# A change to a kernel

A Trainium2 kernel in raw Bass. Each change is traced through the code before it is run; then its result is given, and at the end why.

## The inputs

From the reference program:

~~~python
kernel_name = 'mk_flamingo_gated_d2_seqx_r8_60c9e1'
~~~

The reference program's inputs, by name, type and shape:

~~~text
x: float32 [8, 128, 512]
ctx_4096: float32 [8, 128, 512]
mask_SxS2_bk0: bool [128, 128]
g_xattn: float32 [2]
g_ffn: float32 [2]
L0_xattn_Wq: float32 [512, 4096]
L0_xattn_Wk: float32 [512, 512]
L0_xattn_Wv: float32 [512, 512]
L0_xattn_Wo: float32 [4096, 512]
L0_ffn_gate_w: float32 [512, 8]
L0_ffn_up_w: float32 [512, 1024]
L0_ffn_down_w: float32 [1024, 512]
L0_ffn_fc1_w: float32 [512, 256]
L0_ffn_fc2_w: float32 [256, 512]
L0_ffn_expert_w: float32 [256, 256]
L0_ffn_ln_gamma: float32 [512]
L0_ffn_ln_beta: float32 [512]
L1_xattn_w_q: float32 [512, 512]
L1_xattn_w_k: float32 [128, 512]
L1_xattn_w_v: float32 [128, 512]
L1_xattn_w_out: float32 [512, 512]
L1_ffn_gate_w: float32 [8, 512]
L1_ffn_gate_b: float32 [8]
L1_ffn_expert_w: float32 [8, 512, 512]
L1_ffn_expert_b: float32 [8, 512]
~~~

## The kernel

This version passes the check below. Parts that the changes do not touch are left out, as marked.

~~~python
from contextlib import ExitStack
import concourse.bass as bass
from concourse import mybir
ALU = mybir.AluOpType
ACT = mybir.ActivationFunctionType
F32 = mybir.dt.float32
F32R = mybir.dt.float32r
U8 = mybir.dt.uint8
U32 = mybir.dt.uint32
I32 = mybir.dt.int32
AX_X = mybir.AxisListType.X
P = 128
B = 8
D = 512
KT = D // P
HALF = 4
LN_EPS = 1e-5
KVH = 4
GROUP = 8
QUAD = 4
NQUAD = KVH * GROUP // QUAD
STEPS = NQUAD * B
KEYS = 2 * P
# ... lines 24 to 27 left out
HT1 = P // D1
M1 = H1 // HT1
SHARE1 = H1 // G1
UNITS1 = B * G1
SCALE1 = float(D1) ** -0.5
MASKED = -3.0e38
NE = 8
TILES = B + NE - 1
CHOICE = 6
INT = 1024
LAT = 256
IT = INT // P
LT = LAT // P
def program(nc, x, ctxT, mask, g_xattn, g_ffn, Wq, Wk, Wv, Wo, gate0, up_w, down_w, fc1_w, fc2_w,
            latent_w, ln_gamma, ln_beta, wqT, wkT, wvT, woutT, gate1T, gate1_b, expertT, expert_b, out):
    ctx = ExitStack()
    with ctx:
        def sb(name, shape, dt=F32):
            return ctx.enter_context(nc.sbuf_tensor(name, shape, dt))
        def sem(name):
            return ctx.enter_context(nc.semaphore(name))
        PS = ctx.enter_context(nc.psum_tensor("PS", [P, 8, 512], F32))
        bank = [PS[:, k, :] for k in range(8)]
        X = sb("X", [P, B, D])
# ... lines 52 to 93 left out
        END = (NE + 1) * 4096
        arena = sb("arena", [P, END], F32R)
        arena_end = sb("arena_end", [P, 1024 + P + 2 * KT * NE], F32R)
        late = sb("late", [P, 2048])
        def region(at, words):
            return arena[:, at:at + words] if at < END else arena_end[:, at - END:at - END + words]
        HT = region(0, 8192).rearrange("p (s k t) -> p s k t", s=2, k=KT)
        RA, RB, RC, RD, RE = 8192, 16384, 24576, 32768, 37888
        Wk_r = region(RB, 4096).rearrange("p (s k n) -> p s k n", s=2, k=KT)
        Wv_r = region(RB + 4096, 4096).rearrange("p (s k n) -> p s k n", s=2, k=KT)
        CT = region(RC, 8192).rearrange("p (s k t) -> p s k t", s=2, k=KT)
        wk1_r = region(RA + 4096, 1024).rearrange("p (s k n) -> p s k n", s=2, k=KT)
        wv1_r = region(RA + 5120, 1024).rearrange("p (s k n) -> p s k n", s=2, k=KT)
        stage = region(RD, 4096).rearrange("p (j s n) -> p j s n", j=4, s=2)
        Wq_r = region(RA, 8192).rearrange("p (j s k n) -> p j s k n", j=2, s=2, k=KT)
        Wo_r = region(RB, 8192).rearrange("p (j s h n) -> p j s h n", j=2, s=2, h=QUAD)
        qT = region(RC, 8192).rearrange("p (j s h t) -> p j s h t", j=2, s=2, h=QUAD)
        Kb = region(RD, 1024).rearrange("p (j s t) -> p j s t", j=2, s=2)
        Vb = region(RD + 1024, 1024).rearrange("p (j s k n) -> p j s k n", j=2, s=2, k=2)
        PT = region(RD + 2048, 2048).rearrange("p (s k n) -> p s k n", s=2, k=2)
        OT = region(RD + 4096, 1024).rearrange("p (s n) -> p s n", s=2)
        up_r = region(RA, 8192).rearrange("p (s k n) -> p s k n", s=2, k=KT)
        down_r = region(RB, 8192).rearrange("p (s k n) -> p s k n", s=2, k=IT)
        actT = region(RC, 8192).rearrange("p (s k t) -> p s k t", s=2, k=IT)
        xlT = region(RC, 2048).rearrange("p (s k t) -> p s k t", s=2, k=LT)
# ... lines 119 to 124 left out
        KB = region(RB, 8192).rearrange("p (m s h t) -> p m s h t", m=M1, s=2, h=HT1)
        qT1 = region(RC, 8192).rearrange("p (f s m t) -> p f s m t", f=2, s=2, m=M1)
        OT1 = region(RD, 2048).rearrange("p (j s k t) -> p j s k t", j=2, s=2, k=KT)
        maskr = region(RD + 2048, 512)
# ... lines 129 to 132 left out
        XST = region(0, 2048).rearrange("p (j s k t) -> p j s k t", j=2, s=2, k=KT)
        ys = late.rearrange("p (j n) -> p j n", j=4)
        onehT = region(2048, B * P)[0:NE, :]
        ebias_r = region(RD + 4096, 1024).rearrange("p (s n) -> p s n", s=2)[0:NE]
        zeros = region(RD + 4096, 512).bitcast(F32)
        ebias = V1.rearrange("p b g d -> p (b g d)")[0:NE, 0:D]
        table = late[:, 1024:1536]
        before = table[:, 0:P]
        ones = table[:, P:2 * P]
        starts = table[:, 256:264]
        earlier = table[:, 264:328].rearrange("p (e f) -> p e f", e=NE)
        iota_tiles = table[:, 328:328 + TILES]
        tiles_of = table[:, 416:424]
        first_of = table[:, 424:432]
        slotf = table[:, 432:440]
        blockf = table[:, 440:440 + TILES]
        routing = late[:, 1536:1536 + P]
        gwords = 2 * KT * NE
        gw = region(RE, gwords).rearrange("p (s k n) -> p s k n", s=2, k=KT)
        identr = region(RE + gwords, P)
        def gate_wide(k):
            at = [RE + part * KT * NE + k * NE for part in range(2)]
            return region(at[0], P), region(at[1], P)
        Kscr = nc.dram_tensor("Kscr", [KVH, B, P, 2, KEYS], F32).ap()
        Vscr = nc.dram_tensor("Vscr", [KVH, B, P, 2, 2, P], F32).ap()
        Xscr = nc.dram_tensor("Xscr", [TILES * P, D], F32).ap()
        Yscr = nc.dram_tensor("Yscr", [TILES * P, D], F32).ap()
# ... lines 160 to 205 left out
        eb_loaded = sem("eb_loaded")
        eb_hi = sem("eb_hi")
# ... lines 208 to 227 left out
        mask_made = sem("mask_made")
        kb_zero = sem("kb_zero")
        kb_loaded = [sem(f"kb_loaded{m}") for m in range(M1)]
        q1_mm = sem("q1_mm")
        q1_hi = sem("q1_hi")
# ... lines 233 to 246 left out
        y1_acc = sem("y1_acc")
        tables_made = sem("tables_made")
        xscr_zero = sem("xscr_zero")
        ex_lo = sem("ex_lo")
        g1_rank = sem("g1_rank")
# ... lines 252 to 272 left out
        def kv_jobs(part):
            out = []
            for half in range(2):
                out += [("K", part, h, half) for h in range(KVH)]
                out += [("V", part, half * HALF + b) for b in range(HALF)]
            return out
        JOBS = kv_jobs(0) + [("k1", 0), ("k1", 1), ("v1", 0), ("v1", 1), ("v1t", 0), ("v1t", 1)] + kv_jobs(1)
        HAS_LO = [j[0] in ("K", "V", "k1") for j in JOBS]
        LOS = [sum(HAS_LO[:n + 1]) for n in range(len(JOBS))]
        STORE = [sum(j[0] in "KV" for j in JOBS[:n]) for n in range(len(JOBS))]
        NCTX = 16
        NA = 16
        C_WQ0 = 2
        C_WO0 = C_WQ0 + KT
        C_STEP = C_WO0 + QUAD
        C_UP = C_STEP + STEPS - B
        C_FC = C_UP + 8
        C_DOWN = C_FC + 5
        C_WQ1 = C_DOWN + IT
        C_WOUT = C_WQ1 + KT
        C_EX = C_WOUT + KT
        C_POOL = C_EX + 7 * KT
        C_ALL = C_EX + NE * KT
        ORDER = [6, 5, 7, 2, 1, 3, 4, 0]
# ... lines 297 to 309 left out
        def raw_as(c, parts):
            return raw[:, c % 4, :].rearrange("p (k n) -> p k n", k=parts)
        def mlp_chunk(c):
# ... lines 313 to 323 left out
            if c < C_WQ1:
                k = c - C_DOWN
                return down_v[:, k, :], down_r[:, 0, k, :], down_r[:, 1, k, :], raw[:, c % 4, :]
            if c < C_WOUT:
                k = c - C_WQ1
                return wq1_v[:, k, :], wq1_r[:, 0, k, :], wq1_r[:, 1, k, :], raw[:, c % 4, :]
            k = c - C_WOUT
            return wout_v[:, k, :], wout_r[:, 0, k, :], wout_r[:, 1, k, :], raw[:, c % 4, :]
        def first_chunk(a):
            k, kind = a % 4, a // 4
            if a < 2 * KT:
                k, kind = a // 2, a % 2
            if kind == 0:
                return Wk_v[:, k, :], Wk_r[:, 0, k, :], Wk_r[:, 1, k, :]
            if kind == 2:
                return Wv_v[:, k, :], Wv_r[:, 0, k, :], Wv_r[:, 1, k, :]
            t = 0 if kind == 1 else 512
            return ctx_v[:, k, t:t + 512], CT[:, 0, k, t:t + 512], CT[:, 1, k, t:t + 512]
        def f32(ap):
            return ap.bitcast(F32)
        def product(pe, acc, w, m, first, last):
            pe.matmul(acc, w[0], m[0], start=first, stop=False)
            pe.matmul(acc, w[0], m[1], start=False, stop=False)
            return pe.matmul(acc, w[1], m[0], start=False, stop=last)
        def contract(pe, acc, pairs):
            for n, (w, m) in enumerate(pairs):
                mm = product(pe, acc, w, m, n == 0, n == len(pairs) - 1)
            return mm
        def hilo(buf, *at):
            return buf[(slice(None), 0) + at], buf[(slice(None), 1) + at]
        def steps_of(eng, step):
            for c in range(B):
                step(0, c)
            with eng.Fori(0, 3) as i:
                for c in range(B, B + 16):
                    step(i, c)
            for c in range(B, B + 10):
                step(3, c)
        def number(i, c):
            return 16 * i + c if isinstance(i, int) else None
        def step_chunk(c):
            k, at = c % B, (c // B + 1) % 2
            return hilo(Wq_r[:, at], k) if k < KT else hilo(Wo_r[:, at], k - KT)
        def lnbank(t):
            return bank[6 + t % 2] if t < 3 * B else bank[7]
        def expert_chunk(c):
            e, k = ORDER[(c - C_EX) // KT], (c - C_EX) % KT
            return ex_v[e, k], Ex[e][:, 0, k, :], Ex[e][:, 1, k, :]
        def expert_block_free(eng, c):
            e, k = ORDER[(c - C_EX) // KT], (c - C_EX) % KT
            if k == 0 and e == 1:
                eng.wait_ge(s1_mm, UNITS1)
            if k == 0 and e == 0:
                eng.wait_ge(y1_mm, B)
        A = slice(None)
        block = ctx.enter_context(nc.Block())
        @block.sync
        def _(sp):
            def load_first(a):
                if a >= 8:
                    sp.wait_ge(a_lo, a - 7)
                sp.dma_start(work[:, a % 8, :], first_chunk(a)[0]).then_inc(a_loaded[a % 8], 16)
            def load_raw(c, src, dst=None):
                if c >= 4:
                    sp.wait_ge(chunk_split, c - 3)
                sp.dma_start(raw[:, c % 4, :] if dst is None else dst, src).then_inc(raw_loaded[c % 4], 16)
            def load_late(c):
                src, _, _, dst = mlp_chunk(c)
                load_raw(c, src, dst)
            def load_x(b):
                sp.dma_start(X[:, b, :], x[b]).then_inc(x_loaded[b], 16)
            for a in range(8):
                load_first(a)
            load_x(0)
            load_x(1)
            for g, src in enumerate((g_xattn, g_ffn)):
                sp.dma_start(graw[:, 2 * g:2 * g + 2], src.rearrange("(a n) -> a n", a=1).broadcast_to([P, 2])
                             ).then_inc(small_loaded, 16)
            sp.dma_start(graww, gate0.rearrange("(k p) n -> p k n", p=P)).then_inc(small_loaded, 16)
            sp.dma_start(gw1[:, :, :], gate1T.rearrange("(k p) n -> p k n", p=P)).then_inc(small_loaded, 16)
            sp.dma_start(gb1[:, :], gate1_b.rearrange("(a n) -> a n", a=1).broadcast_to([P, NE])
                         ).then_inc(small_loaded, 16)
            sp.dma_start(mask8[:, :], mask).then_inc(small_loaded, 16)
            for a in range(8, 12):
                load_first(a)
            for b in range(2, B):
                load_x(b)
            for a in range(12, NA):
                load_first(a)
            load_raw(0, wkT.rearrange("(k p) n -> p k n", p=P), raw_as(0, KT))
            load_raw(1, wvT.rearrange("(k p) n -> p k n", p=P), raw_as(1, KT))
            for k in range(2):
                load_raw(C_WQ0 + k, Wq_v[k, :, 0:512])
            for n, job in enumerate(JOBS):
                if job[0] not in ("K", "V"):
                    continue
                s = STORE[n]
                sp.wait_ge(kv_lo, LOS[n])
                for part in range(2):
                    if job[0] == "K":
                        _, cl, h, half = job
                        dst = Kscr[h, half * HALF:(half + 1) * HALF, :, part, cl * P:(cl + 1) * P].rearrange("b p t -> p b t")
                        src = stage[:, s % 4, part, :].rearrange("p (b t) -> p b t", b=HALF)
                    else:
                        _, cl, b = job
                        dst = Vscr[:, b, :, part, cl, :].rearrange("h p n -> p h n")
                        src = stage[:, s % 4, part, :].rearrange("p (h n) -> p h n", h=KVH)
                    sp.dma_start(dst, f32(src)).then_inc(kv_stored[s % 4], 16)
                if s in (5, 6):
                    load_raw(C_WQ0 + s - 3, Wq_v[s - 3, :, 0:512])
            sp.dma_start(gam, ln_gamma.rearrange("(a n) -> a n", a=1).broadcast_to([P, D])).then_inc(gb_loaded, 16)
            sp.dma_start(bet, ln_beta.rearrange("(a n) -> a n", a=1).broadcast_to([P, D])).then_inc(gb_loaded, 16)
            for k in range(QUAD):
                load_raw(C_WO0 + k, Wo_v[k])
            def load_K(i, c):
                src = Kscr[bass.ds(i + c // 16, 1), c % B].rearrange("a p s t -> (a p) s t")
                sp.dma_start(f32(Kb[:, c % 2]), src).then_inc(k_loaded[c % 2], 16)
            def load_V(i, c):
                src = Vscr[bass.ds(i + c // 16, 1), c % B].rearrange("a p s k n -> (a p) s k n")
                sp.dma_start(f32(Vb[:, c % 2]), src).then_inc(v_loaded[c % 2], 16)
            def load_step_chunk(i, c):
                j1, k = c // B + 1, c % B
                if k < KT:
                    src = Wq_v[k, :, bass.ds(1024 * i + 512 * j1, 512)]
                else:
                    src = Wo_v[bass.ds(8 * i + QUAD * j1 + k - KT, 1)].rearrange("a p n -> (a p) n")
                sp.wait_ge(chunk_split, C_STEP + 16 * i + c - 3)
                sp.dma_start(raw[:, (C_STEP + c) % 4, :], src).then_inc(raw_loaded[(C_STEP + c) % 4], 16)
            for s in range(4):
                sp.wait_ge(kv_stored[s], 16 * 2 * 8)
            load_K(0, 0)
            def step(i, c):
                n = number(i, c)
                if n is None or n < STEPS:
                    if n is None or n >= 2:
                        sp.wait_ge(o_mm, 16 * i + c - 1)
                    load_V(i, c)
                if n is None or n + 1 < STEPS:
                    if n is None or n >= 1:
                        sp.wait_ge(s_mm, 2 * (16 * i + c))
                    load_K(i, c + 1)
                if n is None or n < STEPS - B:
                    load_step_chunk(i, c)
                elif n < STEPS:
                    load_late(C_UP + n - (STEPS - B))
            steps_of(sp, step)
            for c in range(C_UP + 8, C_EX):
                load_late(c)
            def load_expert(c):
                if c - 4 >= C_POOL:
                    sp.wait_ge(ex_lo, c - 3 - C_POOL)
                    sp.dma_start(raw[:, c % 4, :], expert_chunk(c)[0]).then_inc(raw_loaded[c % 4], 16)
                else:
                    load_raw(c, expert_chunk(c)[0])
            sp.wait_ge(kb_zero, 1)
            for u in range(B * M1):
                b, m = u // M1, u % M1
                if u >= M1:
                    sp.wait_ge(s1_mm, 2 * (u - M1) + 2)
                for h in range(HT1):
                    g = (m * HT1 + h) // (H1 // G1)
                    sp.dma_start(f32(KB[D1 * h:D1 * (h + 1), m, :, h, :]), f32(KT1[D1 * g:D1 * (g + 1), :, b * P:(b + 1) * P])
                                 ).then_inc(kb_loaded[m], 16)
                if u % 2 == 0 and u // 2 < TILES:
                    if u == 0:
                        sp.wait_ge(tables_made, 1)
                    sp.dma_start(Xscr[u // 2 * P:(u // 2 + 1) * P], zeros).then_inc(xscr_zero, 16)
                if u in (6, 13, 18, 23, 28):
                    for k in range(KT):
                        load_expert(C_EX + KT * (6, 13, 18, 23, 28).index(u) + k)
            for c in range(C_EX + 5 * KT, C_ALL):
                load_expert(c)
                if c == C_EX + 6 * KT:
                    sp.wait_ge(o1_mm, UNITS1)
                    sp.dma_start(ebias, expert_b).then_inc(eb_loaded, 16)
            def load_tile(j):
                sp.dma_start(xs_raw[:, j % 4, :], Xscr[j * P:(j + 1) * P]).then_inc(xs_loaded[j % 4], 16)
            sp.wait_ge(scattered, 16 * B)
            for j in range(4):
                load_tile(j)
            for j in range(TILES):
                if j + 4 < TILES:
                    sp.wait_ge(xs_T, j + 1)
                    load_tile(j + 4)
                sp.wait_ge(y_copied, j + 1)
                sp.dma_start(Yscr[j * P:(j + 1) * P], ys[:, j % 4, :]).then_inc(y_stored[j % 4], 16)
            for b in range(B):
                sp.wait_ge(e_acc, b + 1)
                sp.dma_start(out[b], X[:, b, :]).then_inc(out_stored, 16)
            sp.wait_ge(out_stored, 16 * B)
        @block.gpsimd
        def _(pool):
            made = [0]
            def link(ins):
                made[0] += 1
                ins.then_inc(consts_made, 1)
                pool.wait_ge(consts_made, made[0])
            link(pool.memset(ident[:, :], 0.0))
            link(pool.affine_select(out=ident[:, :], in_=ident[:, :], compare_op=ALU.not_equal, fill=1.0, base=0,
                                    pattern=[[-1, P]], channel_multiplier=1))
            link(pool.iota(iota8[:, :], pattern=[[1, NE]], base=0, channel_multiplier=0,
                           allow_small_or_imprecise_dtypes=True))
            link(pool.memset(mhalf[:, :], -0.5))
            link(pool.memset(V1[:, :, :, :], 1.0))
            def ln_power(t):
                b = t % B
                pool.wait_ge(ln_stat, t + 1)
                pool.tensor_tensor(rstd[:, b:b + 1], vareps[:, b:b + 1], mhalf[:, :], ALU.pow).then_inc(ln_rstd, 1)
            own = [0]
            def split(src, hi, lo):
                pool.tensor_copy(hi, src).then_inc(chunk_hi, 1)
                own[0] += 1
                pool.wait_ge(chunk_hi, own[0])
                pool.tensor_tensor(lo, src, f32(hi), ALU.subtract).then_inc(chunk_split, 1)
            def split_static(c, src, hi, lo):
                pool.wait_ge(raw_loaded[c % 4], 16 * (c // 4 + 1))
                split(src, hi, lo)
            def late_low(c):
                _, hi, lo, src = mlp_chunk(c)
                pool.wait_ge(late_hi, c - C_UP + 1)
                pool.tensor_tensor(lo, src, f32(hi), ALU.subtract).then_inc(chunk_split, 1)
            for t in range(4):
                ln_power(t)
            split_static(0, raw_as(0, KT), wk1_r[:, 0], wk1_r[:, 1])
            split_static(1, raw_as(1, KT), wv1_r[:, 0], wv1_r[:, 1])
            for t in range(4, B):
                ln_power(t)
            for k in range(KT):
                c = C_WQ0 + k
                split_static(c, raw[:, c % 4, :], Wq_r[:, 0, 0, k, :], Wq_r[:, 0, 1, k, :])
            pool.wait_ge(kv_mm, len(JOBS))
            for h in range(QUAD):
                c = C_WO0 + h
                split_static(c, raw[:, c % 4, :], Wo_r[:, 0, 0, h, :], Wo_r[:, 0, 1, h, :])
            def step(i, c):
                n = number(i, c)
                if n is not None and n >= STEPS - 5 and n - (STEPS - 5) < B:
                    ln_power(B + n - (STEPS - 5))
                if n is None or n < STEPS:
                    pr = prob[:, c % 2, :].rearrange("p (h t) -> p h t", h=QUAD)
                    pool.wait_ge(s_rcp, 16 * i + c + 1)
                    pool.tensor_tensor(pr, pr, rinv[:, c % 2, :].unsqueeze(2).broadcast_to([P, QUAD, KEYS]), ALU.mult
                                       ).then_inc(p_norm, 1)
                if n is None or n < STEPS - B:
                    hi, lo = step_chunk(c)
                    pool.wait_ge(step_hi, 16 * i + c + 1)
                    pool.tensor_tensor(lo, raw[:, (C_STEP + c) % 4, :], f32(hi), ALU.subtract).then_inc(chunk_split, 1)
                if n is not None and STEPS - 4 <= n < STEPS:
                    for k in range(2):
                        late_low(C_UP + 2 * (n - (STEPS - 4)) + k)
            steps_of(pool, step)
            ln_power(2 * B - 1)
            for c in range(C_FC, C_DOWN):
                late_low(c)
            def z_power(b):
                pool.wait_ge(z_stat, b + 1)
                pool.tensor_tensor(zrs[:, b:b + 1], zve[:, b:b + 1], mhalf[:, :], ALU.pow).then_inc(z_rstd, 1)
            for u in range(IT):
                late_low(C_DOWN + u)
            pool.wait_ge(gb_made, 2)
            pool.wait_ge(ln_row, 2 * B)
            for b in range(B):
                pool.tensor_tensor(X[:, b, :], X[:, b, :], bet, ALU.add).then_inc(xbeta, 1)
            for b in range(HALF):
                z_power(b)
                ln_power(2 * B + b)
            for k in range(KT):
                late_low(C_WQ1 + k)
            for b in range(HALF, B):
                z_power(b)
                ln_power(2 * B + b)
            pool.wait_ge(m_down, B)
            pool.memset(f32(region(RB, 8192)), 0.0).then_inc(kb_zero, 1)
            pool.memset(zeros, 0.0).then_inc(tables_made, 1)
            for k in range(KT):
                late_low(C_WOUT + k)
            pool.wait_ge(q1_mm, 2 * M1)
            def split_expert(c):
                split_static(c, raw[:, c % 4, :], *expert_chunk(c)[1:])
            for c in range(C_EX, C_EX + 2):
                split_expert(c)
            steps_made = [1]
            def table_link(ins):
                steps_made[0] += 1
                ins.then_inc(tables_made, 1)
                pool.wait_ge(tables_made, steps_made[0])
            for b in range(B - 1):
                ln_power(3 * B + b)
                if b == 4:
                    pool.wait_ge(s1_mm, UNITS1 // 2)
                for c in {0: (2, 3), 1: range(4, 8), 2: range(8, 12), 4: range(12, 16)}.get(b, ()):
                    split_expert(C_EX + c)
            for m in range(M1):
                pool.wait_ge(kb_loaded[m], 16 * HT1 * B)
            table_link(pool.memset(table[:, :], 1.0))
            table_link(pool.affine_select(out=before, in_=ones, compare_op=ALU.is_gt, fill=0.0, base=0,
                                          pattern=[[1, P]], channel_multiplier=-1))
            table_link(pool.affine_select(out=earlier, in_=earlier, compare_op=ALU.is_gt, fill=0.0, base=0,
                                          pattern=[[1, NE], [-1, NE]], channel_multiplier=0))
            table_link(pool.iota(starts, pattern=[[P, NE]], base=0, channel_multiplier=0,
                                 allow_small_or_imprecise_dtypes=True))
            table_link(pool.iota(iota_tiles, pattern=[[1, TILES]], base=0, channel_multiplier=0,
                                 allow_small_or_imprecise_dtypes=True))
            for c in range(C_EX + 4 * KT, C_POOL):
                if c == C_EX + 6 * KT:
                    ln_power(4 * B - 1)
                _, hi, lo = expert_chunk(c)
                pool.wait_ge(ex_hi, c - C_EX - 4 * KT + 1)
                pool.tensor_tensor(lo, raw[:, c % 4, :], f32(hi), ALU.subtract).then_inc(chunk_split, 1)
            pool.wait_ge(slots_made, 1)
            pool.wait_ge(xscr_zero, 16 * TILES)
            for b in range(B):
                pool.wait_ge(xn_rows, b + 1)
                pool.indirect_dma_start(Xscr, bass.IndirectOffsetOnAxis(slot[:, b:b + 1], 0), work[:, b, :], None
                                        ).then_inc(scattered, 16)
            for k in range(4):
                pool.wait_ge(y_stored[k], 16 * len(range(k, TILES, 4)))
            pool.wait_ge(scattered, 16 * B)
            for b in range(B):
                pool.indirect_dma_start(work[:, b, :], None, Yscr, bass.IndirectOffsetOnAxis(slot[:, b:b + 1], 0)
                                        ).then_inc(yrow_loaded[b], 16)
        @block.scalar
        def _(act):
            def first_hi(a):
                act.wait_ge(a_loaded[a % 8], 16 * (a // 8 + 1))
                act.copy(first_chunk(a)[1], work[:, a % 8, :]).then_inc(a_hi, 1)
            def job_hi(n):
                kind = JOBS[n][0]
                act.wait_ge(kv_mm, n + 1)
                if kind in ("K", "V"):
                    s = STORE[n]
                    if s >= 4:
                        act.wait_ge(kv_stored[s % 4], 32 * (s // 4))
                    dst, src = stage[:, s % 4, 0, :], bank[n % 4]
                elif kind == "k1":
                    t = JOBS[n][1] * 512
                    dst, src = KT1[:, 0, t:t + 512], bank[n % 4]
                elif kind == "v1":
                    dst, src = work[:, 6 + JOBS[n][1], :], bank[n % 4]
                else:
                    half = JOBS[n][1]
                    dst = V1[:, half * HALF:(half + 1) * HALF, :, 0:D1]
                    src = bank[n % 4].rearrange("p (b g d) -> p b g d", b=HALF, g=G1)
                    act.wait_ge(consts_made, 5)
                act.copy(dst, src).then_inc(kv_hi, 1)
            def ln_high(t):
                b = t % B
                act.wait_ge(ln_T, t + 1)
                act.copy(HT[:, 0, :, b * P:(b + 1) * P], lnbank(t).rearrange("p (k t) -> p k t", k=KT)).then_inc(ln_hi, 1)
            for a in range(8):
                first_hi(a)
            act.wait_ge(small_loaded, 16 * 6)
            act.activation(gate[:, :], graw[:, :], ACT.Tanh).then_inc(gates_tanh, 1)
            act.copy(gw[:, 0], graww).then_inc(gatew_hi, 1)
            for a in range(8, 12):
                first_hi(a)
            job_hi(0)
            job_hi(1)
            first_hi(12)
            first_hi(13)
            job_hi(2)
# ... lines 685 to 693 left out
            def late_high(c):
                _, hi, _, src = mlp_chunk(c)
                act.wait_ge(raw_loaded[c % 4], 16 * (c // 4 + 1))
                act.copy(hi, src).then_inc(late_hi, 1)
            def q_high(index, h, half):
                act.wait_ge(q_mm, index + 1)
                act.activation(qT[:, half, 0, h, :], bank[6 + h % 2], ACT.Copy, scale=SCALE0).then_inc(q_hi, 1)
            for h in range(QUAD):
                q_high(h, h, 0)
            def step(i, c):
# ... lines 704 to 728 left out
                if n is None or n < STEPS - B:
                    if n is None:
                        act.wait_ge(q_mm if c % B < KT else y_mm, 16 * i + B * (c // B))
                    elif c == 0:
                        act.wait_ge(kv_mm, len(JOBS))
# ... lines 734 to 741 left out
            ln_high(2 * B - 2)
            act.wait_ge(o_mm, STEPS)
            late_high(C_FC)
            late_high(C_FC + 1)
            act.wait_ge(y_mm, STEPS)
            late_high(C_FC + 2)
            late_high(C_FC + 3)
            for half in range(2):
                if half:
                    act.wait_ge(ln_stat, 2 * B + 3)
                act.wait_ge(m_gateT, half + 1)
                act.copy(logitT, bank[3][0:NE, :]).then_inc(m_gate_row, 1)
                if not half:
                    ln_high(2 * B - 1)
                    late_high(C_FC + 4)
                for k in range(LT):
                    act.wait_ge(m_xl, 4 * half + k + 1)
                    act.copy(xlT[:, 0, k, :], bank[k]).then_inc(m_xl_hi, 1)
                if half:
                    ln_high(2 * B)
                    ln_high(2 * B + 1)
                for k in range(LT):
                    act.wait_ge(m_xl, 4 * half + LT + k + 1)
                    act.copy(eoT[:, 0, k, :], bank[2 + k]).then_inc(m_xl_hi, 1)
                if half:
                    ln_high(2 * B + 2)
                    ln_high(2 * B + 3)
                def act_high(u):
                    act.wait_ge(m_sq, u + 1)
                    act.copy(actT[:, 0, u % IT, :], hrow[:, u % 2, :]).then_inc(m_sq_hi, 1)
                for u in range(IT * half, IT * half + IT):
                    if not half:
                        late_high(C_DOWN + u)
                    act.wait_ge(m_up, u + 1)
                    if u % IT < 2:
                        act.wait_ge(ln_T, 2 * B + 4 * half)
                    if u >= 2:
                        act.wait_ge(m_sq_lo, u - 1)
                    act.activation(hrow[:, u % 2, :], bank[u % 4], ACT.Relu).then_inc(m_relu, 1)
                    if u % IT:
                        act_high(u - 1)
                act_high(IT * half + IT - 1)
            act.wait_ge(m_up, 2 * IT)
            for k in range(KT):
                late_high(C_WQ1 + k)
            def q1_high(n):
                half, m = n // M1, n % M1
                act.wait_ge(q1_mm, n + 1)
                act.activation(qT1[:, half, 0, m, :], bank[n % 4], ACT.Copy, scale=SCALE1
                               ).then_inc(q1_hi, 1)
            for b in (4, 5):
                ln_high(2 * B + b)
            for n in range(2 * M1):
                q1_high(n)
                if n in (1, 2):
                    ln_high(2 * B + 5 + n)
            for k in range(KT):
                late_high(C_WOUT + k)
            expert_highs = [C_EX + 4 * KT]
            def expert_high(n):
                for c in range(expert_highs[0], expert_highs[0] + n):
                    expert_block_free(act, c)
                    act.wait_ge(raw_loaded[c % 4], 16 * (c // 4 + 1))
                    act.copy(expert_chunk(c)[1], raw[:, c % 4, :]).then_inc(ex_hi, 1)
                expert_highs[0] += n
            for w in range(UNITS1 + 10):
                if w >= 12 and (w - 12) % G1 == 0 and (w - 12) // G1 < B:
                    b = (w - 12) // G1
                    act.wait_ge(o1_T, b + 1)
                    act.copy(OT1[:, b % 2, 0], bank[7].rearrange("p (k t) -> p k t", k=KT)).then_inc(o1_hi, 1)
                if w >= 17 and (w - 17) % G1 == 0:
                    b = (w - 17) // G1
                    act.wait_ge(ln_T, 3 * B + b + 1)
                    act.copy(hrow[:, b % 2, :], bank[7]).then_inc(g1_xt, 1)
                if 2 <= w < UNITS1 + 2:
                    v = w - 2
                    act.wait_ge(p1_T, v + 1)
                    if v >= 4:
                        act.wait_ge(o1_mm, v - 3)
                    act.copy(probT1[:, v % 4, :], bank[3 + v % 2]).then_inc(p1_copy, 1)
                if w < UNITS1:
                    act.wait_ge(s1_sub, w + 1)
                    act.activation(prob1[:, w % 4, :], prob1[:, w % 4, :], ACT.Exp).then_inc(s1_exp, 1)
                if w == UNITS1 + 8:
                    act.wait_ge(eb_loaded, 16)
                    act.copy(ebias_r[:, 0], ebias).then_inc(eb_hi, 1)
                if w >= UNITS1:
                    expert_high((1, 1, 2, 1, 1, 1, 1, 1, 1, 2)[w - UNITS1])
            act.wait_ge(g1_T, 1)
            act.copy(onehT, PS[0:NE, 6:8, :].rearrange("p a n -> p (a n)")).then_inc(g1_copy, 1)
            expert_high(C_ALL - expert_highs[0])
            def tile_high(j):
                act.wait_ge(xs_T, j + 1)
                if j >= 2:
                    act.wait_ge(e_mm, j - 1)
                act.copy(XST[:, j % 2, 0], bank[4 + j % 2].rearrange("p (k t) -> p k t", k=KT)).then_inc(xs_hi, 1)
            act.wait_ge(b1_mm, B)
            tile_high(0)
            for j in range(TILES):
                if j + 1 < TILES:
                    tile_high(j + 1)
                act.wait_ge(e_mm, j + 1)
                if j >= 4:
                    act.wait_ge(y_stored[j % 4], 16 * (j // 4))
                act.copy(ys[:, j % 4, :], bank[j % 4]).then_inc(y_copied, 1)
        @block.vector
        def _(dve):
            links = [0]
            def link(ins):
                links[0] += 1
                ins.then_inc(chain, 1)
                dve.wait_ge(chain, links[0])
            def first_lo(a):
                _, hi, lo = first_chunk(a)
                dve.wait_ge(a_hi, a + 1)
                dve.tensor_tensor(lo, work[:, a % 8, :], f32(hi), ALU.subtract).then_inc(a_lo, 1)
            def ln_stats(t):
                b = t % B
                if t < B:
                    dve.wait_ge(x_loaded[b], 16)
                link(dve.bn_stats(stats[:, t % 2, :], X[:, b, :]))
                link(dve.bn_aggr(meanvar[:, b, :], stats[:, t % 2, :]))
                dve.tensor_scalar(vareps[:, b:b + 1], meanvar[:, b, 1:2], LN_EPS, None, ALU.add).then_inc(ln_stat, 1)
            def ln_rows(t):
                b = t % B
                dve.wait_ge(ln_rstd, t + 1)
                if t % B >= 2:
                    dve.wait_ge(ln_T, t - 1)
                dve.tensor_scalar(hrow[:, t % 2, :], X[:, b, :], meanvar[:, b, 0:1], rstd[:, b:b + 1],
                                  ALU.subtract, ALU.mult).then_inc(ln_row, 1)
            def ln_low(t):
                b = t % B
                hi, lo = hilo(HT, A, slice(b * P, (b + 1) * P))
                dve.wait_ge(ln_hi, t + 1)
                dve.tensor_tensor(lo, lnbank(t).rearrange("p (k t) -> p k t", k=KT), f32(hi), ALU.subtract).then_inc(ln_lo, 1)
            def job_lo(n):
                if not HAS_LO[n]:
                    return
                dve.wait_ge(kv_hi, n + 1)
                if JOBS[n][0] == "k1":
                    t = JOBS[n][1] * 512
                    hi, lo = hilo(KT1, slice(t, t + 512))
                else:
                    hi, lo = stage[:, STORE[n] % 4, 0, :], stage[:, STORE[n] % 4, 1, :]
                dve.tensor_tensor(lo, bank[n % 4], f32(hi), ALU.subtract).then_inc(kv_lo, 1)
            dve.wait_ge(consts_made, 2)
            dve.tensor_copy(identr, ident[:, :]).then_inc(identr_made, 1)
            for a in range(8):
                first_lo(a)
            dve.wait_ge(gatew_hi, 1)
            dve.tensor_tensor(gw[:, 1], graww, f32(gw[:, 0]), ALU.subtract).then_inc(gatew_lo, 1)
            ln_stats(0)
            ln_stats(1)
            for a in range(8, 12):
                first_lo(a)
            ln_rows(0)
            ln_rows(1)
            ln_stats(2)
            ln_stats(3)
            job_lo(0)
            job_lo(1)
            first_lo(12)
            first_lo(13)
            job_lo(2)
            first_lo(14)
            first_lo(15)
            job_lo(3)
            for t in range(4, B):
                ln_stats(t)
            job_lo(4)
            for b in range(B):
# ... lines 913 to 918 left out
            def q_low(index, h, half):
                dve.wait_ge(q_hi, index + 1)
                dve.scalar_tensor_tensor(out=qT[:, half, 1, h, :], in0=bank[6 + h % 2], scalar=SCALE0,
                                         in1=f32(qT[:, half, 0, h, :]), op0=ALU.mult, op1=ALU.subtract).then_inc(q_lo, 1)
# ... lines 923 to 928 left out
            def maxima(i, c, k):
                dve.wait_ge(s_mm, 2 * (16 * i + c) + k + 1)
                dve.tensor_reduce(nmax[:, c % 2, 2 * k:2 * k + 2], bank[k].rearrange("p (h t) -> p h t", h=2),
                                  AX_X, ALU.max, negate=True).then_inc(s_max, 1)
# ... lines 933 to 969 left out
            def act_low(u):
                dve.wait_ge(m_sq_hi, u + 1)
                dve.tensor_tensor(actT[:, 1, u % IT, :], hrow[:, u % 2, :], f32(actT[:, 0, u % IT, :]), ALU.subtract
                                  ).then_inc(m_sq_lo, 1)
            def z_part(b):
                dve.wait_ge(m_down, b + 1)
                link(dve.tensor_tensor(zrow[:, b % 2, :], bank[4 + b % 2], work[:, b % HALF, :], ALU.add))
                link(dve.bn_stats(stats[:, b % 2, :], zrow[:, b % 2, :]))
                link(dve.bn_aggr(zmv[:, b, :], stats[:, b % 2, :]))
                dve.tensor_scalar(zve[:, b:b + 1], zmv[:, b, 1:2], LN_EPS, None, ALU.add).then_inc(z_stat, 1)
            def z_add(b):
                z = zrow[:, b % 2, :]
                dve.wait_ge(z_rstd, b + 1)
                link(dve.tensor_scalar(z, z, zmv[:, b, 0:1], zrs[:, b:b + 1], ALU.subtract, ALU.mult))
                link(dve.tensor_tensor(z, z, gam, ALU.mult))
                dve.wait_ge(xbeta, b + 1)
                link(dve.tensor_tensor(X[:, b, :], X[:, b, :], z, ALU.add))
                ln_stats(2 * B + b)
            for half in range(2):
# ... lines 989 to 1022 left out
                if half:
# ... lines 1024 to 1039 left out
                    ln_rows(2 * B + 7)
                else:
                    for b in range(HALF):
                        z_part(b)
# ... lines 1044 to 1047 left out
            def q1_low(n):
                half, m = n // M1, n % M1
                hi, lo = hilo(qT1[:, half], m)
                dve.wait_ge(q1_hi, n + 1)
                dve.scalar_tensor_tensor(out=lo, in0=bank[n % 4], scalar=SCALE1, in1=f32(hi),
                                         op0=ALU.mult, op1=ALU.subtract).then_inc(q1_lo, 1)
            for n in range(2 * M1):
                q1_low(n)
                if n in (1, 2):
                    ln_low(2 * B + 5 + n)
            def choose(b, part):
                if part == 0:
                    dve.wait_ge(g1_mm, b + 1)
                else:
                    dve.wait_ge(g1_part, CHOICE * b + part)
                if part == 0:
# ... lines 1064 to 1070 left out
                elif part == 4:
                    done = dve.tensor_scalar(oneh[:, b, :], iota8[:, :], idxf[:, :], None, ALU.is_equal)
                else:
                    done = dve.tensor_tensor(chosen[:, b + 1, :], chosen[:, b, :], oneh[:, b, :], ALU.add)
                done.then_inc(g1_part, 1)
            def slot_rows(b):
                if b == 0:
                    dve.wait_ge(p1_T, UNITS1)
                    dve.wait_ge(o1_mm, UNITS1)
                dve.tensor_scalar(work[:, b, :], X[:, b, :], meanvar[:, b, 0:1], rstd[:, b:b + 1],
                                  ALU.subtract, ALU.mult).then_inc(xn_rows, 1)
# ... lines 1082 to 1132 left out
            dve.tensor_tensor(ebias_r[:, 1], ebias, f32(ebias_r[:, 0]), ALU.subtract).then_inc(eb_lo, 1)
            dve.wait_ge(tables_made, 6)
            sq = routing[:, 0:NE * NE].rearrange("p (e f) -> p e f", e=NE)
            dve.wait_ge(g1_rank, 1)
# ... lines 1137 to 1146 left out
            dve.tensor_copy(slot[:, :], slotf).then_inc(slots_made, 1)
            tl = routing[:, 0:TILES * NE].rearrange("p (j e) -> p j e", j=TILES)
            link(dve.tensor_tensor(tl, first_of.unsqueeze(1).broadcast_to([P, TILES, NE]),
                                   iota_tiles.unsqueeze(2).broadcast_to([P, TILES, NE]), ALU.is_le))
            link(dve.tensor_reduce(blockf, tl, AX_X, ALU.add))
            link(dve.tensor_scalar(blockf, blockf, -1.0, float(NE + 1), ALU.mult, ALU.add))
            dve.tensor_copy(tile_block[0:1, 0:TILES], blockf[0:1, :]).then_inc(blocks_made, 1)
            for b in range(B):
                if b < KT:
# ... lines 1156 to 1160 left out
                dve.scalar_tensor_tensor(out=X[:, b, :], in0=bank[6 + b % 2], scalar=gate[:, 3:4], in1=X[:, b, :],
                                         op0=ALU.mult, op1=ALU.add).then_inc(b1_acc, 1)
            for j in range(TILES):
                dve.wait_ge(xs_hi, j + 1)
                dve.tensor_tensor(XST[:, j % 2, 1], bank[4 + j % 2].rearrange("p (k t) -> p k t", k=KT),
# ... lines 1166 to 1172 left out
        def _(pe):
            def ln_transpose(t):
                if t < 3 * B and t % B >= 2:
                    pe.wait_ge(ln_lo, t - 1)
                pe.wait_ge(ln_row, t + 1)
                for k in range(KT):
                    mm = pe.transpose(lnbank(t)[:, k * P:(k + 1) * P], hrow[:, t % 2, k * P:(k + 1) * P], ident[:, :])
                mm.then_inc(ln_T, 1)
            def tokens(buf, k, t0, n):
                return hilo(buf, k, slice(t0, t0 + n))
            def job(n):
                kind = JOBS[n][0]
                if n >= 4:
                    if HAS_LO[n - 4]:
                        pe.wait_ge(kv_lo, LOS[n - 4])
                    else:
                        pe.wait_ge(kv_hi, n - 3)
                acc = bank[n % 4]
                if kind == "K":
                    _, part, h, half = JOBS[n]
                    src = HT if part else CT
                    for k in range(KT):
                        if n == 0:
                            pe.wait_ge(a_lo, 2 * k + 2)
                        mm = product(pe, acc, tokens(Wk_r, k, h * P, P), tokens(src, k, half * 512, 512), k == 0, k == KT - 1)
                elif kind == "V":
                    _, part, b = JOBS[n]
                    src = HT if part else CT
                    mm = contract(pe, acc, [(tokens(src, k, b * P, P), tokens(Wv_r, k, 0, 512)) for k in range(KT)])
                elif kind in ("k1", "v1"):
                    w, half = wk1_r if kind == "k1" else wv1_r, JOBS[n][1]
                    mm = contract(pe, acc, [(tokens(w, k, 0, P), tokens(CT, k, half * 512, 512)) for k in range(KT)])
                else:
                    half = JOBS[n][1]
                    for b in range(HALF):
# ... lines 1208 to 1228 left out
            def queries(at, acc, slot, h, half):
                return contract(pe, acc, [(tokens(Wq_r[:, slot], k, h * P, P), tokens(HT, k, half * 512, 512))
                                          for k in range(KT)]).then_inc(q_mm, 1)
# ... lines 1232 to 1236 left out
            def step(i, c):
                n = number(i, c)
                half, bb = c // QUAD % 2, c % QUAD
                if n is None or n < STEPS:
                    pe.wait_ge(q_lo, 16 * i + QUAD * (c // QUAD) + QUAD)
                    pe.wait_ge(k_loaded[c % 2], 128 * i + 16 * (c // 2 + 1))
                    for k in range(2):
                        if n is not None and n == 0:
                            pe.wait_ge(kv_lo, LOS[-1])
                        else:
                            pe.wait_ge(s_exp, 2 * (16 * i + c - 1) + k + 1)
                        for h in (2 * k, 2 * k + 1):
# ... lines 1249 to 1287 left out
            def gate_logits(half):
                pe.wait_ge(gatew_lo, 1)
                pe.wait_ge(identr_made, 1)
                contract(pe, bank[3], [(gate_wide(k), tokens(HT, k, half * 512, 512)) for k in range(KT)]).then_inc(m_gateT, 1)
            def gate_rows(half):
                pe.wait_ge(m_gate_row, half + 1)
                for b in range(HALF):
                    mm = pe.transpose(bank[3][:, b * NE:(b + 1) * NE], logitT[:, b * P:(b + 1) * P], ident[0:NE, 0:NE])
                mm.then_inc(m_gate, 1)
            def latent(half):
                pe.wait_ge(chunk_split, C_FC + 2)
                for m in range(LT):
                    mm = contract(pe, bank[m], [(tokens(fc1_r, k, m * P, P), tokens(HT, k, half * 512, 512)) for k in range(KT)])
                    mm.then_inc(m_xl, 1)
            def latent_expert(half):
                pe.wait_ge(chunk_split, C_FC + 3)
                pe.wait_ge(m_xl_lo, 4 * half + LT)
                pe.wait_ge(m_route, half + 1)
                for m in range(LT):
                    mm = contract(pe, bank[2 + m], [(tokens(lat_r, k, m * P, P), hilo(xlT, k)) for k in range(LT)])
                    mm.then_inc(m_xl, 1)
            def latent_out(half):
                pe.wait_ge(chunk_split, C_FC + 5)
                pe.wait_ge(m_xl_lo, 4 * half + 2 * LT)
                for b in range(HALF):
                    r = half * HALF + b
                    if r >= 2:
                        pe.wait_ge(m_fc2_out, r - 1)
                    mm = contract(pe, bank[4 + b % 2], [(tokens(eoT, k, b * P, P), (fc2_r[0][:, k, :], fc2_r[1][:, k, :])) for k in range(LT)])
                    mm.then_inc(m_fc2, 1)
            def up(half):
                pe.wait_ge(chunk_split, C_UP + 8)
                for u in range(IT * half, IT * half + IT):
                    if u % IT < 4:
                        pe.wait_ge(m_xl_lo, 4 * half + 2 * LT)
                    else:
                        pe.wait_ge(m_relu, u - 3)
                    mm = contract(pe, bank[u % 4], [(tokens(up_r, k, (u % IT) * P, P), tokens(HT, k, half * 512, 512))
                                                    for k in range(KT)])
                    mm.then_inc(m_up, 1)
            def down(b):
                if b % HALF < 2:
                    pe.wait_ge(m_fc2_out, HALF * (b // HALF + 1))
                else:
                    pe.wait_ge(z_stat, b - 1)
                for k in range(IT):
                    if b % HALF == 0:
                        pe.wait_ge(chunk_split, C_DOWN + k + 1)
                        pe.wait_ge(m_sq_lo, IT * (b // HALF) + k + 1)
                    mm = product(pe, bank[4 + b % 2], tokens(actT, k, (b % HALF) * P, P), hilo(down_r, k), k == 0, k == IT - 1)
                mm.then_inc(m_down, 1)
# ... lines 1339 to 1370 left out
            def queries1(n):
                half, m = n // M1, n % M1
                if n < 4:
                    pe.wait_ge(m_relu, 2 * IT)
                else:
                    pe.wait_ge(q1_lo, n - 3)
                mm = contract(pe, bank[n % 4], [(tokens(wq1_r, k, m * P, P), tokens(HT, k, half * 512, 512)) for k in range(KT)])
                mm.then_inc(q1_mm, 1)
            pe.wait_ge(chunk_split, C_WOUT)
            pe.wait_ge(ln_lo, 2 * B + HALF)
            for n in range(2 * M1):
                if n == M1:
                    pe.wait_ge(ln_lo, 3 * B)
                queries1(n)
# ... lines 1385 to 1389 left out
            for w in range(UNITS1 + 10):
                if w < UNITS1:
                    b, m, acc = w // G1, w % G1 // 2, bank[w % 3]
                    if w < 3:
                        pe.wait_ge(q1_lo, M1 + w + 1)
                    if w >= 3:
                        pe.wait_ge(s1_sub, w - 2)
# ... lines 1397 to 1402 left out
                if 2 <= w < UNITS1 + 2:
                    v = w - 2
                    pe.wait_ge(s1_exp, v + 1)
                    if v == 0:
                        pe.wait_ge(q1_lo, 2 * M1)
                    if v >= 2:
                        pe.wait_ge(p1_copy, v - 1)
# ... lines 1410 to 1449 left out
            pe.wait_ge(g1_part, CHOICE * B)
            pe.wait_ge(tables_made, 6)
            pe.wait_ge(s1_sub, UNITS1)
            pe.matmul(bank[2][:, 0:(B + 1) * NE], ones, chosen.rearrange("p b e -> p (b e)"), start=True, stop=False)
# ... lines 1454 to 1458 left out
            def block_of(j):
                return pe.value_load(tile_block[0:1, j:j + 1], min_val=1, max_val=NE)
# ... lines 1461 to 1471 left out
            def tile_transpose(j):
                pe.wait_ge(xs_loaded[j % 4], 16 * (j // 4 + 1))
                if j >= 2:
                    pe.wait_ge(xs_lo, j - 1)
                for k in range(KT):
                    mm = pe.transpose(bank[4 + j % 2][:, k * P:(k + 1) * P], xs_raw[:, j % 4, k * P:(k + 1) * P], ident[:, :])
                mm.then_inc(xs_T, 1)
            tile_transpose(0)
            pe.wait_ge(chunk_split, C_POOL)
            pe.wait_ge(ex_lo, C_ALL - C_POOL)
            for j in range(TILES):
                if j + 1 < TILES:
                    tile_transpose(j + 1)
                if j + 2 < TILES:
                    tile_blocks.append(block_of(j + 2))
                pe.wait_ge(xs_lo, j + 1)
# ... lines 1488 to 1492 left out
_ORDER = ["x", "ctxT", "mask", "g_xattn", "g_ffn", "Wq", "Wk", "Wv", "Wo", "gate0", "up_w", "down_w", "fc1_w", "fc2_w",
          "latent_w", "ln_gamma", "ln_beta", "wqT", "wkT", "wvT", "woutT", "gate1T", "gate1_b", "expertT", "expert_b"]
def kernel(**inputs):
# ... lines 1496 to 1516 left out
    for name in _ORDER:
        v = _np.ascontiguousarray(laid[name])
        arrays[f"in_{name}"] = v
        args.append(nc.dram_tensor(f"in_{name}", v.shape, _mybir.dt.from_np(v.dtype), kind="ExternalInput").ap())
    shape = a["x"].shape
    args.append(nc.dram_tensor("out_0", shape, _mybir.dt.float32, kind="ExternalOutput").ap())
# ... lines 1523 to 1526 left out
~~~

## The check

Each version is built for the chip and then run in the instruction-level simulator with its race detector on. The run must end, and the outputs must be finite and agree with the reference within bounds. A version can fail by a data race, a semaphore race, a deadlock, NaN or inf, wrong values, a read of memory that it has not written, or a refusal by the build. The simulator fills memory that was never written with NaN and refuses most reads of bytes that still belong to an earlier tile. The race detector takes semaphore waits and drains, with what follows from them, as order. Queue order serves between TensorE's matmuls and transposes, except in the row-tile case below; on another engine it does not order a compute instruction's write after an earlier compute instruction's read, whatever the distance. It also counts as data races, when nothing orders them, two engines on one PSUM bank and 32-partition quadrant, reads included; two matmuls from different row tiles of one tiling mode into one bank and quadrant; and two Pool instructions in which different Q7 cores both read or both write the same 16 partitions, the cores being counted from each operand's start partition. A wait on an engine's compute instruction covers its earlier compute instructions. Most reads of SBUF or PSUM bytes last written under another tensor's name are refused, padding included.

## Change 1, to the kernel above

~~~diff
--- before.py
+++ after.py
@@ -475,19 +475,16 @@
                     sp.dma_start(raw[:, c % 4, :], expert_chunk(c)[0]).then_inc(raw_loaded[c % 4], 16)
                 else:
                     load_raw(c, expert_chunk(c)[0])
-            sp.wait_ge(kb_zero, 1)
             for u in range(B * M1):
                 b, m = u // M1, u % M1
-                if u >= M1:
+                if u < M1:
+                    sp.wait_ge(kb_zero, u + 1)
+                else:
                     sp.wait_ge(s1_mm, 2 * (u - M1) + 2)
                 for h in range(HT1):
                     g = (m * HT1 + h) // (H1 // G1)
                     sp.dma_start(f32(KB[D1 * h:D1 * (h + 1), m, :, h, :]), f32(KT1[D1 * g:D1 * (g + 1), :, b * P:(b + 1) * P])
                                  ).then_inc(kb_loaded[m], 16)
-                if u % 2 == 0 and u // 2 < TILES:
-                    if u == 0:
-                        sp.wait_ge(tables_made, 1)
-                    sp.dma_start(Xscr[u // 2 * P:(u // 2 + 1) * P], zeros).then_inc(xscr_zero, 16)
                 if u in (6, 13, 18, 23, 28):
                     for k in range(KT):
                         load_expert(C_EX + KT * (6, 13, 18, 23, 28).index(u) + k)
@@ -593,10 +590,15 @@
                 z_power(b)
                 ln_power(2 * B + b)
             pool.wait_ge(m_down, B)
-            pool.memset(f32(region(RB, 8192)), 0.0).then_inc(kb_zero, 1)
+            for m in range(M1):
+                pool.memset(f32(region(RB + 2048 * m, 2048)), 0.0).then_inc(kb_zero, 1)
             pool.memset(zeros, 0.0).then_inc(tables_made, 1)
-            for k in range(KT):
-                late_low(C_WOUT + k)
+            pool.wait_ge(tables_made, 1)
+            for j in range(TILES):
+                pool.dma_start(Xscr[j * P:(j + 1) * P], zeros).then_inc(xscr_zero, 16)
+                if j == TILES // 2:
+                    for k in range(KT):
+                        late_low(C_WOUT + k)
             pool.wait_ge(q1_mm, 2 * M1)
             def split_expert(c):
                 split_static(c, raw[:, c % 4, :], *expert_chunk(c)[1:])
~~~

### Trace

1. The diff in order.
 - SP: the single `sp.wait_ge(kb_zero, 1)` becomes `kb_zero >= u + 1` for u < M1. The wait on `tables_made` and the Xscr zero stores leave the SP loop.
 - Pool: one memset of 8192 words at RB becomes M1 memsets of 2048 words, each adding 1 to `kb_zero`.
 - Pool: after `memset(zeros)` it waits `tables_made >= 1`, then issues TILES stores of `zeros` into Xscr. The four `late_low(C_WOUT + k)` calls now follow store j = 7.

2. Sizes. `TILES = B + NE - 1` = 15. `wv1_r` holds 1024 words as s=2, k=4, so n=128. `qT1` is 8192 = 2·2·M1·512, giving M1 = 4. `KB` is 8192 = M1·2·HT1·128, giving HT1 = 8, D1 = 16 and H1 = 32. `m = w % G1 // 2` with four m values gives G1 = 8, so UNITS1 = 64. One m slice of KB is 2·8·128 = 2048 words, so `RB + 2048 * m` covers exactly `KB[:, m]`. The last slice is 22528..24575, below END = 36864, and `region` stays in `arena`.

3. Does an SP load reach KB before its zeros?
 - u=0 waits for 1 and writes only m=0; u=1 waits for 2; u=3 waits for 4.
 - u=4 returns to m=0 and waits `s1_mm >= 2`.
 - u=31 waits `s1_mm >= 56`.
 - Pool is the only printed incrementer of `kb_zero`, and a wait on its instruction covers its earlier ones. The four memsets are disjoint and all follow `m_down >= B`.
 The KB split closes. An unseen waiter on `kb_zero` cannot be judged, since some lines are left out.

4. Is `tables_made` still counted correctly? `memset(zeros)` gives 1 and Pool now waits for 1. Later `table_link` starts from `steps_made = [1]` and waits for 2 to 6. PE and DVE wait for 6. Nothing else adds in between, so these counts hold.

5. Can the moved work deadlock? Stores 0 to 7 wait only on the memset. Then `late_low(C_WOUT + k)` waits on `late_hi`, which Scalar raises after its `q1_high` calls. Those need q1 matmuls, which do not need Xscr or KB. `chunk_split` keeps its order, and SP raw loads depend on that count only. Stores 8 to 14 follow. No cycle appears.

6. Are the stores legal? `zeros` is an F32 view of [128, 512] and Xscr is F32, so there is no cast. Each store is 128 rows of 2 KiB, and the Pool queue may issue plain DMAs. Destination rows j·128..j·128+127 are disjoint. `zeros` is written by Pool over all 128 partitions before the wait on `tables_made`, so its source is initialised.

7. Is Xscr zeroed before the scatter? The 15 stores add 240 to `xscr_zero`, and Pool executes `pool.wait_ge(xscr_zero, 16 * TILES)` = 240 before `indirect_dma_start(Xscr, ...)`. The stores share one semaphore, but only the full total is waited on, so no partial count is mistaken. SP's `load_tile` follows `scattered >= 128`. The destination side closes.

8. Is the source of the stores safe until they have read it? `zeros = region(RD + 4096, 512)` lies at words 36864..37375. `ebias_r = region(RD + 4096, 1024)` split by s puts `ebias_r[:, 0]` on words 36864..37375, partitions 0..7. Those are the same bytes. Scalar writes them at w = UNITS1 + 8 = 72:
 `act.wait_ge(eb_loaded, 16)` then `act.copy(ebias_r[:, 0], ebias)`.
 What orders a Pool store's read before this write?

9. Following the waits backwards from that copy: `eb_loaded` comes from SP's `ebias` load, issued after `o1_mm >= 64`. Before the change the zero stores were earlier DMAs on that same SP queue. The Trainium skill's DMA page says that when a later descriptor on one queue of one SDMA engine completes, an earlier one has finished reading. That gave the `ebias` load some bearing on those reads, though it says nothing across engines. In the new version the zero stores are on Pool's queue, and by queue order an SP load's completion says nothing about a Pool-issued DMA.

10. Does Pool's own progress help? Its later signals in this stretch are `chunk_hi`, `chunk_split`, `ln_rstd` and `tables_made`, raised by compute instructions. They show that the stores were issued, not that they have read `zeros`. Issue is not completion. The only completion signal is `xscr_zero`, and its only printed wait is Pool's, behind `pool.wait_ge(slots_made, 1)`. `slots_made` is raised by DVE after `dve.tensor_tensor(ebias_r[:, 1], ebias, f32(ebias_r[:, 0]), ...)`, which itself reads the result of the Scalar copy. That wait is therefore downstream of the overwrite and cannot order it. The next Pool-queued DMA is the scatter, also after it.

11. In time, stores 0 to 7 are issued long before w = 72, and stores 8 to 14 before Pool's expert splits, so the bytes read would probably be zeros and the values right. A detector based on waits still finds a DMA read of partitions 0..7 and a Scalar write of the same bytes without an edge. A left-out line might hold a wait on `xscr_zero`, but every printed SP, Scalar and Pool line on the way lacks one.

12. Remaining neighbour: removing the stores from SP takes away `sp.wait_ge(tables_made, 1)`. Its order after `memset(zeros)` mattered only to those stores; `ebias` itself lives in `V1` and is guarded by `o1_mm`. For the Scalar write against the memset of `zeros`, Pool's later compute signals, such as the `chunk_split` that SP's expert loads need, still carry the order.

13. Weighing: the KB split, counts, legality and Xscr order all close. The open place is the reuse of `zeros` as `ebias_r[:, 0]` while the Pool-queued stores have no awaited completion. It holds on every schedule as a missing order, and the values would likely be right. The forecast is a data race.

Verdict before the run: it fails with a data race (chance of passing: 27 in 100).

### Result

The version failed with a data race.

~~~text
RaceCondition: Single-core race (core 0)
WRITE(arena_end) without proper synchronization with prior op READ(arena_end) that updates xscr_zero to 240, but this WRITE only waited on xscr_zero >= 0. The prior op is SDMA packets on SWDGE queue 0 (qPoolDynamic) engines 0,1,2,3,4,5,6,7,8,9,10,11,12,13,14,15 (#14 on engine 0).
Prior Instruction I-1466 :  PL DMACopy out=[dt.float32@Xscr_set+917504:[[512, 128], [1, 512]]] in=[dt.float32@arena_end_set:[[1216, 128], [1, 512]]] queue=qPoolDynamic mode=Copy oob_is_err=True cce_op=AluOpType.bypass single_packet=False ant_dge_precooked=False  update:S[xscr_zero]+=16
Current Instruction I-3101 : ACT TensorCopy wait:S[eb_loaded]>=16 out=[dt.float32r@arena_end_set:[[1216, 8], [1, 512]]] in=[dt.float32@V1_set:[[1088, 8], [1, 512]]]  update:S[eb_hi]++1
~~~

## Trying a fix

Step 10 found it: Scalar's I-3101, writing `ebias_r[:, 0]`, waits only `eb_loaded >= 16`, while Pool's store I-1466 reads the same `zeros` words and raises `xscr_zero` to 240. Scalar, the overwriter, needs that full count itself; no other printed write after the stores reaches those bytes.

~~~diff
--- before.py
+++ after.py
@@ -826,4 +826,5 @@
                     act.activation(prob1[:, w % 4, :], prob1[:, w % 4, :], ACT.Exp).then_inc(s1_exp, 1)
                 if w == UNITS1 + 8:
+                    act.wait_ge(xscr_zero, 16 * TILES)
                     act.wait_ge(eb_loaded, 16)
                     act.copy(ebias_r[:, 0], ebias).then_inc(eb_hi, 1)
~~~

The 15 stores add 16 each, so 240 means every read of `zeros` is over before Scalar writes. No cycle appears: stores 8 to 14 follow the `late_low(C_WOUT + k)` calls, whose `late_hi` Scalar raises before the unit loop. The write by DVE goes to the next 512 words. The remaining risk is a left-out user of these bytes or of `kb_zero`, or a second fault that this one hid; both look unlikely. Chance of passing: 90 in 100.

The patched version passed the check.

The run confirms that Scalar's wait for the full count removes the reported race, and that no deadlock or second fault shows; the patched version was not run on a chip. The patch cures the fault with one added wait. It keeps the KB split and the stores on Pool's queue, and gives up only a copy that starts before the stores have finished. Scalar need not wait for that count itself, as the try says: a wait for it on SP before the `ebias` load would reach the copy through `eb_loaded`.

## Why change 1 failed

The deciding rule, from the Trainium skill's DMA page: within one queue of one DMA engine, a later completion shows that earlier reads have finished. Before the change, later KB loads on SP's queue followed the stores, on the same 16 engines by that page's rule for k. Pool's `kb_loaded` waits proved them complete, and the `chunk_split` counts that SP awaits before the `ebias` load carried this to Scalar through `eb_loaded`. The version before the change passed; that the detector accepted it by this edge is likely, but no message shows it.

On a chip nothing orders the pair either. An early copy would put bias values into tile rows 0..7. Used rows are scattered over after 240, and padding rows are apparently never gathered, so damage to outputs is unclear and not run.

The trace in hindsight. The forecast was right, by the reported cause. Steps 8 to 10 decided it.

Step 5 is false in "SP raw loads depend on that count only": the `load_expert` calls in the KB loop also stand behind SP's waits on `s1_mm`. No deadlock follows.

Step 9 weighed only the `ebias` load and did not mention the later KB loads, whose completion covers all 16 engines' earlier reads.

Step 11 left open a wait in left-out lines; the message settles that none orders this write. The patched version keeps the KB split and store placement, so the doubts closed in steps 3, 5 and 7 stay closed in the simulator.

To carry over. When DMA stores move to another issuing queue, find who later overwrites their source bytes, and check that this writer is ordered after the stores' reads, for example by a wait, directly or through others, on the stores' full completion count, or on the completion of later DMAs on the new queue that cover every DMA engine the stores use. Order that came from later DMAs on the old queue is lost with the move.
